# A change to a kernel

A Trainium2 kernel in raw Bass. Each change is traced through the code before it is run; then its result is given, and at the end why.

## The inputs

From the reference program:

~~~python
kernel_name = 'mk_cond_seq_d4_seqx_r4_8f9353'
~~~

The reference program's inputs, by name, type and shape:

~~~text
x: float32 [8, 512, 256]
cond_2048: float32 [8, 512]
itok_S_0_1023: int32 [512]
mask_BxSx1_fk1: float32 [8, 512, 1]
mask_BxS_ff1: float32 [8, 512]
L0_cond_ln_w: float32 [256]
L0_cond_ln_b: float32 [256]
L0_cond_Wq: float32 [256, 256]
L0_cond_bq: float32 [256]
L0_cond_Wk: float32 [256, 256]
L0_cond_bk: float32 [256]
L0_cond_Wv: float32 [256, 256]
L0_cond_bv: float32 [256]
L0_cond_W_emb: float32 [512, 512]
L0_cond_b_emb: float32 [512]
L0_cond_ln2_w: float32 [256]
L0_cond_ln2_b: float32 [256]
L0_cond_W_out: float32 [256, 256]
L0_cond_b_out: float32 [256]
L1_cond_ln_g: float32 [256]
L1_cond_ln_b: float32 [256]
L1_cond_ada_w: float32 [768, 512]
L1_cond_ada_b: float32 [768]
L1_cond_in_proj_w: float32 [1024, 256]
L1_cond_conv_w: float32 [512, 4]
L1_cond_conv_b: float32 [512]
L1_cond_x_proj_w: float32 [96, 512]
L1_cond_dt_proj_w: float32 [512, 64]
L1_cond_dt_proj_b: float32 [512]
L1_cond_A_log: float32 [512, 16]
L1_cond_D_param: float32 [512]
L1_cond_out_proj_w: float32 [256, 512]
L2_cond_norm_w: float32 [256]
L2_cond_norm_b: float32 [256]
L2_cond_q_w: float32 [256, 256]
L2_cond_q_b: float32 [256]
L2_cond_k_w: float32 [256, 256]
L2_cond_k_b: float32 [256]
L2_cond_v_w: float32 [256, 256]
L2_cond_v_b: float32 [256]
L2_cond_emb_w: float32 [512, 512]
L2_cond_emb_b: float32 [512]
L2_cond_sb_norm_w: float32 [256]
L2_cond_sb_norm_b: float32 [256]
L2_cond_out_w: float32 [256, 256]
L2_cond_out_b: float32 [256]
L3_cond_W_ada: float32 [512, 768]
L3_cond_b_ada: float32 [768]
L3_cond_gamma: float32 [256]
L3_cond_beta: float32 [256]
L3_cond_W_in: float32 [256, 1024]
L3_cond_conv_w: float32 [512, 1, 4]
L3_cond_conv_b: float32 [512]
L3_cond_W_xp: float32 [512, 96]
L3_cond_W_dt: float32 [64, 512]
L3_cond_b_dt: float32 [512]
L3_cond_A_log: float32 [512, 16]
L3_cond_D_param: float32 [512]
L3_cond_W_out: float32 [512, 256]
~~~

## The kernel

This version passes the check below. Parts that the changes do not touch are left out, as marked.

~~~python
from contextlib import ExitStack
import numpy as np
import concourse.bass as bass
from concourse import mybir
F32 = mybir.dt.float32
I32 = mybir.dt.int32
BF16 = mybir.dt.bfloat16
ALU = mybir.AluOpType
ACT = mybir.ActivationFunctionType
AX = mybir.AxisListType
P = 128
B, T, D = 8, 512, 256
TB = T // P
DH = D // P
# ... lines 15 to 20 left out
DI = 512
JB = DI // P
N = 16
R = 64
XD = R + 2 * N
TAPS = 4
# ... lines 27 to 40 left out
NVEC = _at
# ... lines 42 to 45 left out
def vec(tile, name):
    a, n = VEC_LAYOUT[name]
    return tile[:, a:a + n]
class Chain:
    def __init__(self, eng, sem, per, b):
        self.eng, self.sem, self.per, self.base, self.n = eng, sem, per, b * per, 0
# ... lines 52 to 69 left out
def linear_attention(nc, io, keep):
    with ExitStack() as ctx:
        sb = lambda name, shape: ctx.enter_context(nc.sbuf_tensor("l0_" + name, shape, F32))
        sems = Semaphores(nc, ctx)
        sem = lambda name: sems("l0_" + name)
        pb = lambda name: ctx.enter_context(nc.psum_tensor("l0_" + name, [P, 2, T], F32))
        vecs, ident, ones, eps, coef = (keep[k] for k in ("vecs", "ident", "ones", "eps", "coef"))
# ... lines 77 to 88 left out
        x_in = sb("x_in", [P, 2, TB, D])
        xn = sb("xn", [P, TB, D])
        xnT = sb("xnT", [P, DH, T])
        stats, moments, rstd = sb("stats", [P, TB, 6]), sb("moments", [P, TB, 2]), sb("rstd", [P, TB])
# ... lines 93 to 105 left out
        w_in, x_ld, heads_ok, stored = sem("w_in"), [sem("x_ld_even"), sem("x_ld_odd")], sem("heads_ok"), keep["x1_stored"]
        moments_ok, rstd_ok, xn_ok, xn_tr, xnT_ok = sem("moments"), sem("rstd"), sem("xn"), sem("xn_tr"), sem("xnT")
# ... lines 108 to 117 left out
        st_ok, qmax_ok, qsum_ok, qinv_ok, kinv_ok, st2_ok, ln_a, ln_b = (
            sem("st"), sem("qmax"), sem("qsum"), sem("qinv"), sem("kinv"), sem("st2"), sem("ln_a"), sem("ln_b"))
# ... lines 120 to 139 left out
        with nc.Block("layer0") as block:
# ... lines 141 to 327 left out
            def _(act):
# ... lines 329 to 335 left out
                def ln_rstd(b, mom, mom_ok, out, step, ok):
                    act.wait_ge(mom_ok, b + 1)
                    act.activation(out[:], mom[:, :, 1], ACT.Ln, bias=eps[:]).then_inc(step, 1)
                    act.wait_ge(step, b + 1)
                    act.activation(out[:], out[:], ACT.Exp, scale=-0.5).then_inc(ok, 1)
# ... lines 341 to 347 left out
                def body(b, p, has_prev, has_next):
# ... lines 349 to 351 left out
                    for h in range(DH):
                        last = act.activation(xnT[:, h, :], ps_t[:, h, :], ACT.Identity, scale=vec(vecs, "L0_ln_w")[:, h:h + 1],
                                              bias=vec(vecs, "L0_ln_b")[:, h:h + 1])
# ... lines 355 to 392 left out
            def _(pe):
# ... lines 394 to 409 left out
                def cond_turn(name):
                    for part in range(2 * DH):
                        first = part if name in ("L0", "L2") else (part + DH) % (2 * DH)
# ... lines 413 to 500 left out
UNITS = N * JB
DA_RING, DBU_RING, H_RING = 8, 3, 16
SUM_LAG = 9
EXP_LN = "natural_log_exp_and_others"
CREDIT = 8
# ... lines 506 to 512 stand in the diff
    if s >= DBU_RING:
        return DBU_RING
    return next(d for d in range(1, UNITS + 1) if d > s and dbu_slot(s - d + UNITS) == dbu_slot(s))
def h_slot(s):
    return s % H_RING
def mamba(nc, io, keep, layer, src, dst, gathered):
    pre = f"l{layer}_"
    L = f"L{layer}"
    li = STYLE.index(L)
    with ExitStack() as ctx:
        sb = lambda name, shape, dt=F32: ctx.enter_context(nc.sbuf_tensor(pre + name, shape, dt))
        sems = Semaphores(nc, ctx)
        sem = lambda name: sems(pre + name)
        vecs, ident, eps, coef = (keep[k] for k in ("vecs", "ident", "eps", "coef"))
        w_in, w_x, w_dt, w_out = sb("w_in", [P, DH, 2 * DI]), sb("w_x", [P, JB, XD]), sb("w_dt", [R, DI]), sb("w_out", [P, JB, D])
        gate = sb("gate", [P, 2, D])
        a_neg = sb("a_neg", [P, JB * N])
        x_in = sb("x_in", [P, TB, D])
        stats, moments, rstd = sb("stats", [P, TB, 6]), sb("moments", [P, TB, 2]), sb("rstd", [P, TB])
        modT = sb("modT", [P, DH, T])
        conv_in = sb("conv_in", [P, JB, T + TAPS - 1])
        work = sb("work", [P, JB, T])
        u = sb("u", [P, JB, T])
        z = sb("z", [P, 2, TB, DI])
        x_dbl = sb("x_dbl", [XD, 2, T])
        dt_in = conv_in[:, :, TAPS - 1:]
        dt = sb("dt", [P, 2, JB, T])
        duT = sb("duT", [P, 2, TB, DI])
        b_tok = sb("b_tok", [P, 2, TB, N])
# ... lines 542 to 548 stand in the diff
        res = sb("res", [P, TB, D])
        x_loads = TB if gathered else 1
        res_steps = OUT_PARTS
        idx = idx_x = y_rows = None
        if gathered:
# ... lines 554 to 556 left out
        ps_y = ctx.enter_context(nc.psum_tensor(pre + "ps_y", [P, JB, T], F32))
        ps_dbu = ctx.enter_context(nc.psum_tensor(pre + "ps_dbu", [P, DBU_RING, T], F32))
        misc = ctx.enter_context(nc.psum_tensor(pre + "misc", [P, T], F32))
        w_ld, a_exp_ok, pad_ok, x_ld, idx_ld, idx_ok = sem("w_ld"), sem("a_exp"), sem("pad"), sem("x_ld"), sem("idx_ld"), sem("idx_ok")
        mom_ok, rstd_ok, xn_ok, xn_tr, mod_ok = sem("mom"), sem("rstd"), sem("xn"), sem("xn_tr"), sem("mod")
        in_mm, xc_ok, conv_ok, z_ok, u_ok, xd_mm, xd_ok, b_tr, b_ok = (
            sem("in_mm"), sem("xc"), sem("conv"), sem("z"), sem("u"), sem("xd_mm"), sem("xd"), sem("b_tr"), sem("b"))
        dt_mm, dti_ok, ln_ok, dt_ok, du_ok, duT_tr, duT_ok = (
            sem("dt_mm"), sem("dti"), sem("ln"), sem("dt"), sem("du"), sem("duT_tr"), sem("duT"))
# ... lines 566 to 576 stand in the diff
        def first(b):
            return isinstance(b, int) and b == 0
        def early(b):
            return isinstance(b, int) and b < 2
        def bank(b, use, i=0):
            if not first(b):
                return misc[:]
            if use in ("x", "dt", "du"):
# ... lines 585 to 590 stand in the diff
            with eng.Fori(0, 2) as two:
                body(two * 2 + 1, 1, True, True, True)
                body(two * 2 + 2, 0, True, True, True)
            body(B - 3, (B - 3) % 2, True, True, True)
            body(B - 2, (B - 2) % 2, True, True, False)
            body(B - 1, (B - 1) % 2, True, False, False)
        passed_v, passed_p = sem("passed_v"), sem("passed_p")
        with nc.Block(f"layer{layer}") as block:
            @block.sync
            def _(sp):
# ... lines 601 to 603 left out
                def load_x(b):
                    if not gathered:
                        if not first(b):
                            sp.wait_ge(xn_tr, b * DH)
                        sp.dma_start(x_in[:], rows_of(src, b)).then_inc(x_ld, 16)
# ... lines 609 to 617 left out
                def gate_load(b, p):
                    if not early(b):
                        sp.wait_ge(og_ok, b * OUT_PARTS - OUT_PARTS)
                    sp.dma_start(gate[:, p, :], io["gates"][(0 if layer == 1 else 1), bass.ds(b, 1), :].to_broadcast([P, D])).then_inc(gate_ld, 16)
                def res_load(b):
                    sp.wait_ge(stored, b * 16 + 16)
                    sp.dma_start(res[:], rows_of(src, b)).then_inc(res_ld, 16)
                def out(b):
# ... lines 626 to 645 stand in the diff
                    gate_load(b, p)
                def y_store(b, p, tp):
                    sp.wait_ge(og_ok, b * OUT_PARTS + tp + 1)
                    sp.dma_start(y_dram[p][tp * 2 * P:(tp + 1) * 2 * P, :].rearrange("(k p) d -> p k d", p=P), og[:, tp, :, :]).then_inc(y_st, 16)
                sp.sem_inc(stored, 16)
                sp.sem_inc(y_st, 16)
                load_x(0)
                for tile, name in ((w_in, "w_in"), (w_x, "w_x"), (w_dt, "w_dt"), (w_out, "w_out")):
# ... lines 654 to 666 left out
            @block.scalar
            def _(act):
                act.preload_act_table_set(EXP_LN)
                act.activation(a_neg[:], vec(vecs, L + "_A_log"), ACT.Exp).then_inc(a_exp_ok, 1)
                act.wait_ge(a_ok, 1)
# ... lines 672 to 684 stand in the diff
                                   bias=coef[:, li, 1, half, bass.ds(b, 1)]).then_inc(mod_ok, 1)
                def x_part(b, j):
                    act.wait_ge(in_mm, b * JB + j + 1)
                    act.activation(conv_in[:, j, TAPS - 1:], bank(b, "x", j), ACT.Copy).then_inc(xc_ok, 1)
                def z_part(b, p, t):
                    act.wait_ge(z_mm, b * TB + t + 1)
# ... lines 691 to 697 stand in the diff
                        act.wait_ge(sum_ok, b * UNITS - UNITS + JB + H_RING)
                    act.activation(u[:], work[:], ACT.Silu).then_inc(u_ok, 1)
                def silu_z(b, p):
                    act.wait_ge(z_ok, b * TB + TB)
                    act.activation(z[:, p, :, :], z[:, p, :, :], ACT.Silu).then_inc(zs_ok, 1)
                def turned(b, j):
                    act.wait_ge(y_tr, b * JB + j + 1)
                    act.activation(y[:, j, :], misc[:], ACT.Copy).then_inc(yd_ok, 1)
                def xd(b, p):
                    act.wait_ge(xd_mm, b + 1)
# ... lines 708 to 717 stand in the diff
                def softplus_log(b, j):
                    act.wait_ge(dt_exp, b * JB + j + 1)
                    act.activation(work[:, j, :], work[:, j, :], ACT.Ln, bias=1.0).then_inc(ln_ok, 1)
                def du_tok(b, p, t):
# ... lines 722 to 745 stand in the diff
                        act.wait_ge(scan_ok, b * UNITS + s + 1 - DA_RING + CREDIT)
                        act.activation(dA[:, s % DA_RING, :], dt[:, p, j, :], ACT.Exp, scale=a_neg[:, j * N + n:j * N + n + 1]).then_inc(da_ok, 1)
                        if n + 1 < N:
                            if j == 0:
                                act.wait_ge(dbu_ok, b * UNITS + n * JB + CREDIT)
# ... lines 751 to 770 stand in the diff
            @block.vector
            def _(dve):
                dve.memset(conv_in[:, :, 0:TAPS - 1], 0.0).then_inc(pad_ok, 1)
                dve.sem_inc(scan_ok, CREDIT)
# ... lines 775 to 796 stand in the diff
                        dve.wait_ge(xc_ok, b * JB + j + 1)
                        if j == 0 and not first(b):
                            dve.wait_ge(dt_ok, b * JB)
# ... lines 800 to 811 stand in the diff
                def y_gate(b, p, j):
                    dve.wait_ge(sum_ok, b * UNITS + UNITS - JB + j + 1 + H_RING)
                    if j == 0:
                        dve.wait_ge(out_mm, b * OUT_PARTS + 1)
                        dve.wait_ge(zs_ok, b + 1)
                    dve.tensor_tensor(y[:, j, :].rearrange("p (t c) -> p t c", c=P), ps_y[:, j, :].rearrange("p (t c) -> p t c", c=P),
                                      z[:, p, :, j * P:(j + 1) * P], ALU.mult).then_inc(y_ok, 1)
                def out_gate(b, p, tp):
                    dve.wait_ge(out_mm, b * OUT_PARTS + tp + 2)
                    dve.wait_ge(res_ok, b * res_steps + CREDIT)
                    if tp == 0:
                        dve.wait_ge(gate_ld, b * 16 + 16)
# ... lines 824 to 837 stand in the diff
                            post_step(s, b - 1, 1 - p)
                        dve.wait_ge(da_ok, b * UNITS + s + 1)
                        dve.wait_ge(dbu_ok, b * UNITS + s + 1 + CREDIT)
                        dve.wait_ge(sum_ok, b * UNITS + s + 1)
# ... lines 842 to 850 stand in the diff
                for j in range(JB):
                    y_gate(B - 1, (B - 1) % 2, j)
                for s in range(UNITS):
                    post_step(s, B - 1, (B - 1) % 2)
            @block.gpsimd
            def _(pool):
# ... lines 857 to 860 left out
                def next_rows(b):
                    pool.wait_ge(xn_tr, b * DH)
                    pool.sem_inc(passed_p, 1)
                    pool.tensor_scalar(idx_x[:], idx_x[:], float(T), None, ALU.add).then_inc(idx_ok, 1)
                def gather_x(b, t):
                    if t == 0 and not first(b):
                        pool.wait_ge(idx_ok, b)
                        pool.sem_inc(passed_p, 1)
                    pool.indirect_dma_start(x_in[:, t, :], None, src[:, :], bass.IndirectOffsetOnAxis(ap=idx_x[:, t:t + 1], axis=0)).then_inc(x_ld, 16)
# ... lines 870 to 880 stand in the diff
                        pool.wait_ge(res_ld, b * 16 + 16)
                    pool.tensor_tensor(res[:, 2 * tp:2 * tp + 2, :], res[:, 2 * tp:2 * tp + 2, :], og[:, tp, :, :], ALU.add).then_inc(res_ok, 1)
                def gather_y(b, p, t):
                    if t == 0:
                        pool.wait_ge(y_st, b * OUT_PARTS * 16 + OUT_PARTS * 16 + 16)
                        pool.wait_ge(res_ok, b * OUT_PARTS + CREDIT)
                        pool.sem_inc(passed_p, 1)
                    pool.indirect_dma_start(y_rows[:, t, :], None, y_dram[p], bass.IndirectOffsetOnAxis(ap=idx[:, t:t + 1], axis=0)).then_inc(yr_ld, 16)
                def residual_rows(b, tp):
                    pool.wait_ge(yr_ld, (b * TB + TB) * 16)
                    if tp == 0:
                        pool.wait_ge(res_ld, b * 16 + 16)
                    pool.tensor_tensor(res[:, 2 * tp:2 * tp + 2, :], res[:, 2 * tp:2 * tp + 2, :], y_rows[:, 2 * tp:2 * tp + 2, :], ALU.add).then_inc(res_ok, 1)
# ... lines 894 to 924 stand in the diff
                        gather_y(B - 1, (B - 1) % 2, t)
                    for tp in range(OUT_PARTS):
                        residual_rows(B - 1, tp)
                else:
                    for tp in range(OUT_PARTS):
                        residual(B - 1, tp)
            @block.tensor
            def _(pe):
# ... lines 933 to 935 left out
                def xn_half(b, half):
                    pe.wait_ge(xn_ok, b + 1)
                    if first(b):
                        pass
                    elif half:
# ... lines 941 to 987 stand in the diff
                        last = pe.matmul(bank(b, "xd")[0:XD, :], w_x[:, k, :], u[:, k, :], start=(k == 0), stop=(k == JB - 1), skip_group_check=True)
                    if half:
                        last.then_inc(xd_mm, 1)
                def b_turn(b, p):
                    pe.wait_ge(xd_ok, b + 1)
                    for t in range(TB):
                        last = pe.transpose(misc[:, t * XD:(t + 1) * XD], x_dbl[:, p, t * P:(t + 1) * P], ident[0:XD, 0:XD])
                    last.then_inc(b_tr, 1)
                def dt_proj(b, p, j):
                    if first(b):
                        pass
# ... lines 999 to 1016 stand in the diff
                def out_proj(b, t):
                    tp, i = t // 2, t % 2
                    if i:
# ... lines 1020 to 1058 stand in the diff
                        if s >= SUM_LAG:
                            sum_states(b, s - SUM_LAG)
                        elif has_post:
                            sum_states(b - 1, UNITS - SUM_LAG + s)
                        if j == 0:
                            pe.wait_ge(dub_ok, b * N + n + 1)
                        pe.wait_ge(scan_ok, b * UNITS + s + 1 - dbu_back(s) + CREDIT)
# ... lines 1066 to 1080 stand in the diff
                for j in range(JB):
                    y_turn(B - 1, j, False)
                for t in range(TB):
                    out_proj(B - 1, t)
        sems.clear(f"layer{layer}_clear")
# ... lines 1086 to 1098 left out
def softmax_attention(nc, io, keep):
    with ExitStack() as ctx:
        sb = lambda name, shape, dt=F32: ctx.enter_context(nc.sbuf_tensor("l2_" + name, shape, dt))
        sems = Semaphores(nc, ctx)
        sem = lambda name: sems("l2_" + name)
        vecs, ident, ones, eps, coef = (keep[k] for k in ("vecs", "ident", "ones", "eps", "coef"))
# ... lines 1105 to 1109 left out
        x_in = sb("x_in", [P, TB, D])
        xnT = sb("xnT", [P, DH, T])
        stats, moments, rstd = sb("stats", [P, TB, 6]), sb("moments", [P, TB, 2]), sb("rstd", [P, TB])
# ... lines 1113 to 1129 left out
        ps_y = ctx.enter_context(nc.psum_tensor("l2_ps_y", [P, T], F32))
# ... lines 1131 to 1133 left out
        w_ld, fill_ok, mask_ok, mask_p1, mask_p2, mask_p3, mask_st = (
            sem("w_ld"), sem("fill"), sem("mask"), sem("mask_p1"), sem("mask_p2"), sem("mask_p3"), sem("mask_st"))
        x_ld, mom_ok, rstd_ok, xn_ok, xn_tr, xnT_ok = sem("x_ld"), sem("mom"), sem("rstd"), sem("xn"), sem("xn_tr"), sem("xnT")
# ... lines 1137 to 1139 left out
        s_mm, smax_ok, m_tr, m1_ok, mr_ok, m2p_ok, m3_ok, exp_mm, exp_ok, pv_ok, yt_ok, y_tr, y_ok, inv_ok = (
# ... lines 1141 to 1145 left out
        st_ok, ln_a, ln_b, passed, passed_p = sem("st"), sem("ln_a"), sem("ln_b"), sem("passed"), sem("passed_p")
# ... lines 1147 to 1153 left out
        def first(b):
            return isinstance(b, int) and b == 0
# ... lines 1156 to 1167 left out
        with nc.Block("layer2") as block:
            @block.sync
            def _(sp):
                sp.sem_inc(stored, 16)
                def load_x(b):
                    if not first(b):
                        sp.wait_ge(xn_tr, b * DH)
                    sp.dma_start(x_in[:], rows_of(io["x2"], b)).then_inc(x_ld, 16)
# ... lines 1176 to 1286 left out
                def ln_stats(b, t2):
                    if t2 == 0:
                        dve.wait_ge(x_ld, b * 16 + 16)
                    for t in (2 * t2, 2 * t2 + 1):
                        last = dve.bn_stats(stats[:, t, :], x_in[:, t, :])
                    if t2:
                        last.then_inc(st_ok, 1)
                def ln_moments(b):
                    dve.wait_ge(st_ok, b + 1)
                    dve.sem_inc(passed, 1)
                    for t in range(TB):
                        last = dve.bn_aggr(moments[:, t, :], stats[:, t, :])
                    last.then_inc(mom_ok, 1)
                def ln_apply(b, t2):
                    if t2 == 0:
                        dve.wait_ge(rstd_ok, b + 1)
                    for t in (2 * t2, 2 * t2 + 1):
                        last = dve.tensor_scalar(x_in[:, t, :], x_in[:, t, :], moments[:, t, 0:1], rstd[:, t:t + 1], ALU.subtract, ALU.mult)
                    if t2:
                        last.then_inc(xn_ok, 1)
# ... lines 1307 to 1447 left out
                def ln_rstd(b, mom, mom_sem, out, step, ok):
                    act.wait_ge(mom_sem, b + 1)
                    act.activation(out[:], mom[:, :, 1], ACT.Ln, bias=eps[:]).then_inc(step, 1)
                    act.wait_ge(step, b + 1)
                    act.activation(out[:], out[:], ACT.Exp, scale=-0.5).then_inc(ok, 1)
# ... lines 1453 to 1533 left out
                def xn_half(b, h):
                    pe.wait_ge(xn_ok, b + 1)
                    take(halves[h], xnT_ok, b * DH + h + 1)
                    for t in range(TB):
                        last = pe.transpose(halves[h][:, t * P:(t + 1) * P], x_in[:, t, h * P:(h + 1) * P], ident[:])
                    last.then_inc(xn_tr, 1)
# ... lines 1540 to 1686 left out
def build(nc, io):
    with ExitStack() as ctx:
        sb = lambda name, shape: ctx.enter_context(nc.sbuf_tensor(name, shape, F32))
        keep = {
            "vecs": sb("vecs", [P, NVEC]),
            "ident": sb("ident", [P, P]),
# ... lines 1693 to 1695 left out
            "x1_stored": [ctx.enter_context(nc.semaphore(f"x1_stored_{p}")) for p in ("even", "odd")],
# ... lines 1697 to 1708 left out
    vecs = np.zeros((P, NVEC), np.float32)
# ... lines 1710 to 1775 left out
~~~

## The check

Each version is built for the chip and then run in the instruction-level simulator with its race detector on. The run must end, and the outputs must be finite and agree with the reference within bounds. A version can fail by a data race, a semaphore race, a deadlock, NaN or inf, wrong values, a read of memory that it has not written, or a refusal by the build. The simulator fills memory that was never written with NaN and refuses most reads of bytes that still belong to an earlier tile. The race detector takes semaphore waits and drains, with what follows from them, as order. Queue order serves between TensorE's matmuls and transposes, except in the row-tile case below; on another engine it does not order a compute instruction's write after an earlier compute instruction's read, whatever the distance. It also counts as data races, when nothing orders them, two engines on one PSUM bank and 32-partition quadrant, reads included; two matmuls from different row tiles of one tiling mode into one bank and quadrant; and two Pool instructions in which different Q7 cores both read or both write the same 16 partitions, the cores being counted from each operand's start partition. A wait on an engine's compute instruction covers its earlier compute instructions. Most reads of SBUF or PSUM bytes last written under another tensor's name are refused, padding included.

## Change 1, to the kernel above

~~~diff
--- before.py
+++ after.py
@@ -506,7 +506,7 @@
 C_GROUP = 4
 C_LOADS = N // C_GROUP
 OUT_PARTS = TB // 2
-PREP_V = 1 + JB * (TAPS - 1)
+PREP_V = JB * (TAPS - 1)
 def dbu_slot(s):
     return s % DBU_RING
 def dbu_back(s):
@@ -542,7 +542,8 @@
         c_all = sb("c_all", [P, 2, C_GROUP, T])
         dub = sb("dub", [P, 2, TB, DI])
         dA = sb("dA", [P, DA_RING, T])
-        shift = sb("shift", [P, TB])
+        shift, neg_rstd = sb("shift", [P, TB]), sb("neg_rstd", [P, TB])
+        diag_d = sb("diag_d", [P, JB, P])
         h = sb("h", [P, H_RING, T])
         y = sb("y", [P, JB, T])
         og = sb("og", [P, 2, 2, D])
@@ -566,11 +567,11 @@
         c_st, c_ld = sem("c_st"), [sem("c_ld0"), sem("c_ld1")]
         dub_ok, da_ok, dbu_ok, scan_ok, hc_ok, sum_ok = (
             sem("dub"), sem("da"), sem("dbu"), sem("scan"), sem("hc"), sem("sum"))
-        z_mm, zs_ok, skip_ok, y_tr, yd_ok = sem("z_mm"), sem("zs"), sem("skip"), sem("y_tr"), sem("yd")
+        z_mm, zs_ok, y_tr, yd_ok = sem("z_mm"), sem("zs"), sem("y_tr"), sem("yd")
         y_ok, out_mm, og_ok, res_ld, res_ok, stored, y_st, yr_ld = (
             sem("y"), sem("out_mm"), sem("og"), sem("res_ld"), sem("res"), sem("stored"), sem("y_st"), sem("yr_ld"))
-        gate_ld, prep_v, ln_step, dt_exp, a_ok, shift_ok = (
-            sem("gate_ld"), sem("prep_v"), sem("ln_step"), sem("dt_exp"), sem("a_ok"), sem("shift"))
+        gate_ld, prep_v, ln_step, dt_exp, a_ok, dtr_ok, shift_ok, diag_ok, st_ok = (
+            sem("gate_ld"), sem("prep_v"), sem("ln_step"), sem("dt_exp"), sem("a_ok"), sem("dtr"), sem("shift"), sem("diag_d"), sem("st"))
         def rows_of(ap, b):
             return ap[bass.ds(b * T, T), :].rearrange("(k p) d -> p k d", p=P)
         y_dram = (io["y_even"], io["y_odd"])
@@ -585,6 +586,8 @@
                 return ps_y[:, i, :]
             if use == "xn":
                 return ps_dbu[:, i, :]
+            if use == "z":
+                return (ps_dbu[:, 2, :], misc[:], ps_dbu[:, 0, :], ps_dbu[:, 1, :])[i]
             return ps_dbu[:, 2, :] if use == "xd" else misc[:]
         def batches(eng, body):
             body(0, 0, False, True, True)
@@ -626,20 +629,21 @@
                     sp.wait_ge(res_ok, b * res_steps + res_steps + CREDIT)
                     sp.dma_start(rows_of(dst, b), res[:]).then_inc(stored, 16)
                 def body(b, p, has_post, has_prep, has_far):
+                    if has_far:
+                        load_x(b + 2)
                     if has_post:
                         res_load(b - 1)
                     c_load(b, p, 2)
-                    if has_far:
-                        load_x(b + 2)
                     c_load(b, p, 3)
                     if has_prep:
                         c_out(b + 1, 1 - p)
+                    if has_post and gathered:
+                        for tp in range(OUT_PARTS):
+                            y_store(b - 1, 1 - p, tp)
+                    if has_prep:
                         sp.wait_ge(c_st, b * 16 + 32)
                         c_load(b + 1, 1 - p, 0)
                     if has_post:
-                        if gathered:
-                            for tp in range(OUT_PARTS):
-                                y_store(b - 1, 1 - p, tp)
                         out(b - 1)
                     if has_prep:
                         c_load(b + 1, 1 - p, 1)
@@ -672,13 +676,17 @@
                 def ln_rstd(b):
                     act.wait_ge(mom_ok, b + 1)
                     act.activation(rstd[:], moments[:, :, 1], ACT.Ln, bias=eps[:]).then_inc(ln_step, 1)
-                    act.wait_ge(ln_step, b + 1)
-                    act.activation(rstd[:], rstd[:], ACT.Exp, scale=-0.5).then_inc(rstd_ok, 1)
-                def ln_apply(b):
-                    act.wait_ge(shift_ok, b + 1)
-                    for t in range(TB):
+                    act.wait_ge(ln_step, b * 2 + 1)
+                    act.activation(rstd[:], rstd[:], ACT.Exp, scale=-0.5).then_inc(ln_step, 1)
+                    act.wait_ge(ln_step, b * 2 + 2)
+                    act.activation(neg_rstd[:], rstd[:], ACT.Copy, scale=-1.0).then_inc(rstd_ok, 1)
+                def ln_apply(b, part):
+                    if part == 0:
+                        act.wait_ge(shift_ok, b + 1)
+                    for t in (2 * part, 2 * part + 1):
                         last = act.activation(x_in[:, t, :], x_in[:, t, :], ACT.Identity, scale=rstd[:, t:t + 1], bias=shift[:, t:t + 1])
-                    last.then_inc(xn_ok, 1)
+                    if part:
+                        last.then_inc(xn_ok, 1)
                 def mod(b, half):
                     act.wait_ge(xn_tr, b * DH + half + 1)
                     act.activation(modT[:, half, :], bank(b, "xn", half), ACT.Identity, scale=coef[:, li, 0, half, bass.ds(b, 1)],
@@ -691,7 +699,7 @@
                     if t == 0:
                         if not early(b):
                             act.wait_ge(y_ok, b * JB - JB)
-                    act.activation(z[:, p, t, :], misc[:], ACT.Copy).then_inc(z_ok, 1)
+                    act.activation(z[:, p, t, :], bank(b, "z", t), ACT.Copy).then_inc(z_ok, 1)
                 def silu_u(b):
                     act.wait_ge(conv_ok, b * JB + JB)
                     if not first(b):
@@ -708,10 +716,9 @@
                     if not early(b):
                         act.wait_ge(c_st, b * 16 - 16)
                     act.activation(x_dbl[:, p, :], bank(b, "xd")[0:XD, :], ACT.Copy).then_inc(xd_ok, 1)
-                def dt_raw(b, j):
-                    act.wait_ge(dt_mm, b * JB + j + 1)
-                    act.activation(dt_in[:, j, :], bank(b, "dt", j), ACT.Identity, bias=vec(vecs, L + "_dt_b")[:, j:j + 1])
-                    act.activation(work[:, j, :], bank(b, "dt", j), ACT.Abs, bias=vec(vecs, L + "_dt_b")[:, j:j + 1]).then_inc(dti_ok, 1)
+                def softplus_abs(b, j):
+                    act.wait_ge(dtr_ok, b * JB + j + 1)
+                    act.activation(work[:, j, :], dt_in[:, j, :], ACT.Abs).then_inc(dti_ok, 1)
                 def softplus_exp(b, j):
                     act.wait_ge(dti_ok, b * JB + j + 1)
                     act.activation(work[:, j, :], work[:, j, :], ACT.Exp, scale=-1.0).then_inc(dt_exp, 1)
@@ -722,24 +729,31 @@
                     act.wait_ge(duT_tr, b * TB + t + 1)
                     act.activation(duT[:, p, t, :], bank(b, "du", t), ACT.Copy).then_inc(duT_ok, 1)
                 def prep_step(s, b, p):
-                    if s == 3: ln_rstd(b)
-                    if s == 6: ln_apply(b)
-                    if s in (10, 12): mod(b, (s - 10) // 2)
-                    if s in (14, 18, 22, 26): x_part(b, (s - 14) // 4)
-                    if s == 36: xd(b, p)
-                    if s in (40, 42, 44, 46): dt_raw(b, (s - 40) // 2)
+                    if s in (3, 6, 9, 12): x_part(b, (s - 3) // 3)
+                    if s == 33: xd(b, p)
+                    if s in (40, 42, 44, 46): softplus_abs(b, (s - 40) // 2)
                     if s in (41, 43, 45, 47): softplus_exp(b, (s - 41) // 2)
                     if s in (42, 44, 46, 48): softplus_log(b, (s - 42) // 2)
+                    if first(b):
+                        if s in (13, 14, 15, 16): z_part(b, p, s - 13)
+                    elif s in (45, 47, 49, 51): z_part(b, p, (s - 45) // 2)
                     if s in (57, 59, 61, 63): du_tok(b, p, (s - 57) // 2)
+                def far_step(s, b):
+                    if s == 31: ln_rstd(b)
+                    if s in (36, 37): ln_apply(b, s - 36)
+                    if s in (53, 55): mod(b, (s - 53) // 2)
                 def scale_rows(p, n, t):
                     return act.activation(dub[:, n % 2, t, :], duT[:, p, t, :], ACT.Copy, scale=b_tok[:, p, t, n:n + 1])
+                def first_rows(b, p, t):
+                    act.wait_ge(duT_ok, b * TB + t + 1)
+                    if t == 0:
+                        act.wait_ge(b_ok, b + 1)
+                        if not first(b):
+                            act.wait_ge(dbu_ok, b * UNITS - JB + CREDIT)
+                    last = scale_rows(p, 0, t)
+                    if t == TB - 1:
+                        last.then_inc(dub_ok, 1)
                 def body(b, p, has_post, has_prep, has_far):
-                    act.wait_ge(duT_ok, b * TB + TB)
-                    act.wait_ge(b_ok, b + 1)
-                    act.wait_ge(dbu_ok, b * UNITS - JB + CREDIT)
-                    for t in range(TB):
-                        last = scale_rows(p, 0, t)
-                    last.then_inc(dub_ok, 1)
                     act.wait_ge(dt_ok, b * JB + JB)
                     for s in range(UNITS):
                         n, j = s // JB, s % JB
@@ -751,20 +765,31 @@
                             last = scale_rows(p, n + 1, j)
                             if j == TB - 1:
                                 last.then_inc(dub_ok, 1)
-                        if s in (1, 3, 5, 7): z_part(b, p, s // 2)
-                        if has_post and s in (16, 20, 24, 28): turned(b - 1, (s - 16) // 4)
-                        if s == 32:
+                        if has_post and s in (14, 16, 18, 20): turned(b - 1, (s - 14) // 2)
+                        if s == 28:
                             if has_prep:
                                 silu_u(b + 1)
                             silu_z(b, p)
                             act.preload_act_table_set(EXP_LN)
+                        if has_far: far_step(s, b + 2)
                         if has_prep:
                             prep_step(s, b + 1, 1 - p)
-                for s in range(UNITS):
-                    if s == 32:
-                        silu_u(0)
-                        act.preload_act_table_set(EXP_LN)
-                    prep_step(s, 0, 0)
+                            if n + 1 == N: first_rows(b + 1, 1 - p, j)
+                def opening():
+                    ln_rstd(0)
+                    for part in range(2):
+                        ln_apply(0, part)
+                    for half in range(DH):
+                        mod(0, half)
+                    for s in range(UNITS):
+                        if s == 28:
+                            silu_u(0)
+                            act.preload_act_table_set(EXP_LN)
+                        far_step(s, 1)
+                        prep_step(s, 0, 0)
+                    for t in range(TB):
+                        first_rows(0, 0, t)
+                opening()
                 batches(act, body)
                 for j in range(JB):
                     turned(B - 1, j)
@@ -775,22 +800,22 @@
                 dve.wait_ge(pad_ok, 1)
                 dve.wait_ge(a_exp_ok, 1)
                 dve.tensor_scalar(a_neg[:], a_neg[:], -1.0, None, ALU.mult).then_inc(a_ok, 1)
-                def ln_stats_half(b):
-                    dve.wait_ge(x_ld, (b + 1) * 16 * x_loads)
-                    for t in range(TB // 2):
-                        dve.bn_stats(stats[:, t, :], x_in[:, t, :])
-                def ln_stats(b):
-                    for t in range(TB // 2, TB):
+                for j in range(JB):
+                    last = dve.tensor_scalar(diag_d[:, j, :], ident[:], vec(vecs, L + "_D")[:, j:j + 1], None, ALU.mult)
+                last.then_inc(diag_ok, 1)
+                def ln_stats(b, part):
+                    if part == 0:
+                        dve.wait_ge(x_ld, (b + 1) * 16 * x_loads)
+                    for t in (2 * part, 2 * part + 1):
                         last = dve.bn_stats(stats[:, t, :], x_in[:, t, :])
-                    last.then_inc(prep_v, 1)
-                    dve.wait_ge(prep_v, b * PREP_V + 1)
+                    if part:
+                        last.then_inc(st_ok, 1)
+                def ln_moments(b):
+                    dve.wait_ge(st_ok, b + 1)
                     dve.sem_inc(passed_v, 1)
                     for t in range(TB):
                         last = dve.bn_aggr(moments[:, t, :], stats[:, t, :])
                     last.then_inc(mom_ok, 1)
-                def ln_shift(b):
-                    dve.wait_ge(rstd_ok, b + 1)
-                    dve.scalar_tensor_tensor(shift[:], moments[:, :, 0], -1.0, rstd[:], ALU.mult, ALU.mult).then_inc(shift_ok, 1)
                 def tap(b, j, k):
                     wcol = VEC_LAYOUT[L + "_conv_w"][0] + j * TAPS
                     if k == 0:
@@ -800,12 +825,15 @@
                         dve.tensor_scalar(work[:, j, :], conv_in[:, j, 0:T], vecs[:, wcol:wcol + 1],
                                           vec(vecs, L + "_conv_b")[:, j:j + 1], ALU.mult, ALU.add).then_inc(prep_v, 1)
                     else:
-                        dve.wait_ge(prep_v, b * PREP_V + 1 + j * (TAPS - 1) + k)
+                        dve.wait_ge(prep_v, b * PREP_V + j * (TAPS - 1) + k)
                         dve.scalar_tensor_tensor(work[:, j, :], conv_in[:, j, k:k + T], vecs[:, wcol + k:wcol + k + 1], work[:, j, :],
                                                  ALU.mult, ALU.add).then_inc(prep_v if k < TAPS - 1 else conv_ok, 1)
                 def b_copy(b, p):
                     dve.wait_ge(b_tr, b + 1)
                     dve.tensor_copy(b_tok[:, p, :, :], misc[:, 0:TB * XD].rearrange("p (t c) -> p t c", c=XD)[:, :, R:R + N]).then_inc(b_ok, 1)
+                def dt_raw(b, j):
+                    dve.wait_ge(dt_mm, b * JB + j + 1)
+                    dve.tensor_scalar(dt_in[:, j, :], bank(b, "dt", j), vec(vecs, L + "_dt_b")[:, j:j + 1], None, ALU.add).then_inc(dtr_ok, 1)
                 def softplus_sum(b, p, j):
                     dve.wait_ge(ln_ok, b * JB + j + 1)
                     dve.scalar_tensor_tensor(dt[:, p, j, :], dt_in[:, j, :], 0.0, work[:, j, :], ALU.max, ALU.add).then_inc(dt_ok, 1)
@@ -824,14 +852,15 @@
                     dve.tensor_tensor(og[:, tp, :, :], misc[:].rearrange("p (k d) -> p k d", d=D),
                                       gate[:, p:p + 1, :].to_broadcast([P, 2, D]), ALU.mult).then_inc(og_ok, 1)
                 def prep_step(s, b, p):
-                    if s == 0: ln_stats_half(b)
-                    if s == 1: ln_stats(b)
-                    if s == 4: ln_shift(b)
-                    if 15 <= s < 15 + JB * TAPS: tap(b, (s - 15) // TAPS, (s - 15) % TAPS)
-                    if s == 37: b_copy(b, p)
-                    if s in (44, 46, 48, 50): softplus_sum(b, p, (s - 44) // 2)
+                    if 9 <= s < 9 + JB * TAPS: tap(b, (s - 9) // TAPS, (s - 9) % TAPS)
+                    if s == 34: b_copy(b, p)
+                    if s in (36, 38, 40, 42): dt_raw(b, (s - 36) // 2)
+                    if s in (43, 45, 47, 49): softplus_sum(b, p, (s - 43) // 2)
+                def far_step(s, b):
+                    if s in (25, 26): ln_stats(b, s - 25)
+                    if s == 27: ln_moments(b)
                 def post_step(s, b, p):
-                    if s in (49, 52): out_gate(b, p, (s - 49) // 3)
+                    if s in (24, 28): out_gate(b, p, (s - 24) // 4)
                 def body(b, p, has_post, has_prep, has_far):
                     for s in range(UNITS):
                         if has_post:
@@ -842,9 +871,15 @@
                         dve.tensor_tensor_scan(h[:, h_slot(s), :], dA[:, s % DA_RING, :], ps_dbu[:, dbu_slot(s), :],
                                                0.0, ALU.mult, ALU.add).then_inc(scan_ok, 1)
                         if has_post and s in (5, 6, 7, 8): y_gate(b - 1, 1 - p, s - 5)
+                        if has_far:
+                            far_step(s, b + 2)
                         if has_prep:
                             prep_step(s, b + 1, 1 - p)
+                for part in range(2):
+                    ln_stats(0, part)
+                ln_moments(0)
                 for s in range(UNITS):
+                    far_step(s, 1)
                     prep_step(s, 0, 0)
                 dve.wait_ge(w_ld, 16 * 4)
                 batches(dve, body)
@@ -870,11 +905,9 @@
                 def dt_u(b, p, j):
                     pool.wait_ge(dt_ok, b * JB + j + 1)
                     pool.tensor_tensor(dt_in[:, j, :], dt[:, p, j, :], u[:, j, :], ALU.mult).then_inc(du_ok, 1)
-                def skip_term(b, j):
-                    pool.wait_ge(xd_mm, b + 1)
-                    pool.wait_ge(du_ok, b * JB + j + 1)
-                    pool.sem_inc(passed_p, 1)
-                    pool.tensor_scalar(u[:, j, :], u[:, j, :], vec(vecs, L + "_D")[:, j:j + 1], None, ALU.mult).then_inc(skip_ok, 1)
+                def ln_shift(b):
+                    pool.wait_ge(rstd_ok, b + 1)
+                    pool.tensor_tensor(shift[:], moments[:, :, 0], neg_rstd[:], ALU.mult).then_inc(shift_ok, 1)
                 def residual(b, tp):
                     pool.wait_ge(og_ok, b * OUT_PARTS + tp + 1)
                     if tp == 0:
@@ -894,31 +927,32 @@
                 def body(b, p, has_post, has_prep, has_far):
                     for s in range(UNITS):
                         if gathered and has_far:
-                            if s == 16: next_rows(b + 2)
-                            if s in (18, 20, 22, 24): gather_x(b + 2, (s - 18) // 2)
+                            if s == 4: next_rows(b + 2)
+                            if s in (6, 8, 10, 12): gather_x(b + 2, (s - 6) // 2)
                         if gathered and has_post:
-                            if s in (56, 57, 58, 59): gather_y(b - 1, 1 - p, s - 56)
-                            if s in (62, 63): residual_rows(b - 1, s - 62)
+                            if s in (40, 41, 42, 43): gather_y(b - 1, 1 - p, s - 40)
+                            if s in (53, 58): residual_rows(b - 1, (s - 53) // 5)
                         if has_post:
-                            if not gathered and s in (51, 54): residual(b - 1, (s - 51) // 3)
+                            if not gathered and s in (34, 37): residual(b - 1, (s - 34) // 3)
+                        if has_far and s == 32: ln_shift(b + 2)
                         n, j = s // JB, s % JB
                         if s % (C_GROUP * JB) == 0:
                             g = n // C_GROUP
                             pool.wait_ge(c_ld[g % 2], b * 32 + (g // 2) * 16 + 16)
                         pool.wait_ge(scan_ok, b * UNITS + s + 1 + CREDIT)
                         pool.tensor_tensor(h[:, h_slot(s), :], h[:, h_slot(s), :], c_all[:, (n // C_GROUP) % 2, n % C_GROUP, :], ALU.mult).then_inc(hc_ok, 1)
-                        if has_prep and s in (44, 46, 48, 50): dt_u(b + 1, 1 - p, (s - 44) // 2)
-                        if has_prep and s in (52, 53, 54, 55): skip_term(b + 1, s - 52)
+                        if has_prep and s in (43, 45, 47, 49): dt_u(b + 1, 1 - p, (s - 43) // 2)
                 if gathered:
                     for t in range(TB):
                         gather_x(0, t)
+                ln_shift(0)
+                if gathered:
                     next_rows(1)
                     for t in range(TB):
                         gather_x(1, t)
+                ln_shift(1)
                 for j in range(JB):
                     dt_u(0, 0, j)
-                for j in range(JB):
-                    skip_term(0, j)
                 batches(pool, body)
                 if gathered:
                     for t in range(TB):
@@ -941,47 +975,48 @@
                         pe.wait_ge(mod_ok, b * DH + 1)
                     else:
                         pe.wait_ge(z_ok, b * TB)
+                        pe.wait_ge(b_ok, b)
                     for t in range(TB):
                         last = pe.transpose(bank(b, "xn", half)[:, t * P:(t + 1) * P], x_in[:, t, half * P:(half + 1) * P], ident[:])
                     last.then_inc(xn_tr, 1)
-                def in_proj(b, e, after_post):
+                def in_proj(b, e):
                     if e == 0:
                         pe.wait_ge(mod_ok, b * DH + DH)
-                    elif first(b):
-                        pass
-                    elif after_post:
-                        pe.wait_ge(yd_ok, (b - 2) * JB + e)
-                    else:
+                    elif not first(b):
                         pe.wait_ge(xc_ok, b * JB + e)
                     for k in range(DH):
                         last = pe.matmul(bank(b, "x", e), w_in[:, k, e * P:(e + 1) * P], modT[:, k, :], start=(k == 0), stop=(k == DH - 1))
                     last.then_inc(in_mm, 1)
                 def z_proj(b, t):
-                    if t == 0:
-                        pe.wait_ge(duT_ok, b * TB + TB)
+                    if first(b):
+                        pass
+                    elif t == 0:
+                        pe.wait_ge(dtr_ok, b * JB + JB)
                     else:
                         pe.wait_ge(z_ok, b * TB + t)
                     for k in range(DH):
-                        last = pe.matmul(misc[:], modT[:, k, t * P:(t + 1) * P], w_in[:, k, DI:2 * DI], start=(k == 0), stop=(k == DH - 1))
+                        last = pe.matmul(bank(b, "z", t), modT[:, k, t * P:(t + 1) * P], w_in[:, k, DI:2 * DI], start=(k == 0), stop=(k == DH - 1))
                     last.then_inc(z_mm, 1)
                 def y_turn(b, j, x_too):
                     pe.wait_ge(y_ok, b * JB + j + 1)
-                    if x_too:
-                        pe.wait_ge(xc_ok, (b + 2) * JB + j + 1)
-                    elif j:
+                    if j:
                         pe.wait_ge(yd_ok, b * JB + j)
+                    elif x_too:
+                        pe.wait_ge(xc_ok, (b + 2) * JB + JB)
                     elif isinstance(b, int) and b == B - 1:
                         pe.wait_ge(og_ok, b * OUT_PARTS)
                     else:
-                        pe.wait_ge(z_ok, b * TB + 2 * TB)
+                        pe.wait_ge(duT_ok, (b + 1) * TB + TB)
                     for t in range(TB):
                         last = pe.transpose(misc[:, t * P:(t + 1) * P], y[:, j, t * P:(t + 1) * P], ident[:])
                     last.then_inc(y_tr, 1)
                 def x_proj(b, half, after_post):
                     if half == 0:
                         pe.wait_ge(u_ok, b + 1)
+                        if first(b):
+                            pe.wait_ge(z_ok, 1)
                         if after_post:
-                            pe.wait_ge(yd_ok, b * JB - JB)
+                            pe.wait_ge(og_ok, b * OUT_PARTS - OUT_PARTS)
                         else:
                             pe.wait_ge(xc_ok, b * JB + JB)
                     for k in (2 * half, 2 * half + 1):
@@ -999,18 +1034,18 @@
                     elif j == 0:
                         pe.wait_ge(b_ok, b + 1)
                     else:
-                        pe.wait_ge(dti_ok, b * JB + j)
+                        pe.wait_ge(dtr_ok, b * JB + j)
                     pe.matmul(bank(b, "dt", j), w_dt[:, j * P:(j + 1) * P], x_dbl[0:R, p, :], start=True, stop=True).then_inc(dt_mm, 1)
-                def du_turn(b, t, after_post):
+                def du_turn(b, t, before_far):
                     pe.wait_ge(du_ok, b * JB + JB)
                     if first(b):
                         pass
                     elif t:
                         pe.wait_ge(duT_ok, b * TB + t)
-                    elif after_post:
-                        pe.wait_ge(og_ok, b * OUT_PARTS - OUT_PARTS)
+                    elif before_far:
+                        pe.wait_ge(mod_ok, (b + 1) * DH + DH)
                     else:
-                        pe.wait_ge(dti_ok, b * JB + JB)
+                        pe.wait_ge(z_ok, b * TB + TB)
                     for j in range(JB):
                         last = pe.transpose(bank(b, "du", t)[:, j * P:(j + 1) * P], dt_in[:, j, t * P:(t + 1) * P], ident[:])
                     last.then_inc(duT_tr, 1)
@@ -1020,39 +1055,41 @@
                         pass
                     elif tp:
                         pe.wait_ge(og_ok, b * OUT_PARTS + tp)
-                    elif isinstance(b, int) and b >= B - 2:
-                        pe.wait_ge(yd_ok, b * JB + JB)
                     else:
                         pe.wait_ge(yd_ok, b * JB + JB)
-                        pe.wait_ge(dti_ok, b * JB + 3 * JB)
                     for k in range(JB):
                         last = pe.matmul(misc[:, i * D:(i + 1) * D], y[:, k, t * P:(t + 1) * P], w_out[:, k, :], start=(k == 0), stop=(k == JB - 1),
                                          skip_group_check=True)
                     if i:
                         last.then_inc(out_mm, 1)
-                def prep_step(s, b, p, after_post):
-                    if first(b) and s == 10:
-                        pe.wait_ge(w_ld, 16 * 4)
-                    if s in (9, 11): xn_half(b, (s - 9) // 2)
-                    if s in (12, 16, 20, 24): in_proj(b, (s - 12) // 4, after_post)
-                    if s in (34, 35): x_proj(b, s - 34, after_post)
-                    if s == 37: b_turn(b, p)
-                    if s in (39, 41, 43, 45): dt_proj(b, p, (s - 39) // 2)
-                    if s in (56, 58, 60, 62): du_turn(b, (s - 56) // 2, after_post)
-                def add_turned(j, src, start, stop):
-                    for t in range(TB):
-                        last = pe.matmul(ps_y[:, j, t * P:(t + 1) * P], src[:, t * P:(t + 1) * P], ident[:], is_transpose=True,
-                                         start=(start and t == 0), stop=stop, skip_group_check=True)
-                    return last
+                def prep_step(s, b, p, after_post, before_far):
+                    if s in (1, 4, 7, 10): in_proj(b, (s - 1) // 3)
+                    if first(b):
+                        if s in (11, 12, 13, 14): z_proj(b, s - 11)
+                    elif s in (44, 46, 48, 50): z_proj(b, (s - 44) // 2)
+                    if s in (30, 31): x_proj(b, s - 30, after_post)
+                    if s == 34: b_turn(b, p)
+                    if s in (36, 38, 40, 42): dt_proj(b, p, (s - 36) // 2)
+                    if s in (56, 58, 60, 62): du_turn(b, (s - 56) // 2, before_far)
+                def far_step(s, b):
+                    if s in (52, 54): xn_half(b, (s - 52) // 2)
+                def skip_term(b, j):
+                    if not first(b):
+                        pe.wait_ge(y_ok, b * JB - JB + j + 1)
+                    elif j == 0:
+                        pe.wait_ge(diag_ok, 1)
+                    for t in range(TB):
+                        pe.matmul(ps_y[:, j, t * P:(t + 1) * P], u[:, j, t * P:(t + 1) * P], diag_d[:, j, :], start=(t == 0), stop=False,
+                                  skip_group_check=True)
                 def sum_states(b, s):
                     n, j = s // JB, s % JB
                     if n == 0:
-                        if not first(b):
-                            pe.wait_ge(y_ok, b * JB - JB + j + 1)
-                        pe.wait_ge(skip_ok, b * JB + j + 1)
-                        add_turned(j, u[:, j, :], True, False)
+                        skip_term(b, j)
                     pe.wait_ge(hc_ok, b * UNITS + s + 1 + CREDIT)
-                    add_turned(j, h[:, h_slot(s), :], False, n == N - 1).then_inc(sum_ok, 1)
+                    for t in range(TB):
+                        last = pe.matmul(ps_y[:, j, t * P:(t + 1) * P], h[:, h_slot(s), t * P:(t + 1) * P], ident[:], is_transpose=True,
+                                         start=False, stop=(n == N - 1), skip_group_check=True)
+                    last.then_inc(sum_ok, 1)
                 def body(b, p, has_post, has_prep, has_far):
                     for s in range(UNITS):
                         n, j = s // JB, s % JB
@@ -1066,15 +1103,20 @@
                         for t in range(TB):
                             last = pe.transpose(ps_dbu[:, dbu_slot(s), t * P:(t + 1) * P], dub[:, n % 2, t, j * P:(j + 1) * P], ident[:])
                         last.then_inc(dbu_ok, 1)
-                        if s in (0, 2, 4, 6): z_proj(b, s // 2)
-                        if has_post and s in (14, 18, 22, 26):
-                            y_turn(b - 1, (s - 14) // 4, has_prep)
-                        if has_post and s in (47, 48, 50, 51):
-                            out_proj(b - 1, (47, 48, 50, 51).index(s))
+                        if has_post and s in (13, 15, 17, 19):
+                            y_turn(b - 1, (s - 13) // 2, has_prep)
+                        if has_post and s in (21, 22, 25, 26):
+                            out_proj(b - 1, (21, 22, 25, 26).index(s))
+                        if has_far:
+                            far_step(s, b + 2)
                         if has_prep:
-                            prep_step(s, b + 1, 1 - p, has_post)
+                            prep_step(s, b + 1, 1 - p, has_post, has_far)
+                for half in range(DH):
+                    xn_half(0, half)
+                pe.wait_ge(w_ld, 16 * 4)
                 for s in range(UNITS):
-                    prep_step(s, 0, 0, False)
+                    far_step(s, 1)
+                    prep_step(s, 0, 0, False, True)
                 batches(pe, body)
                 for s in range(UNITS - SUM_LAG, UNITS):
                     sum_states(B - 1, s)
~~~

### Trace

1. Hunks in diff order.
   - `PREP_V` goes from 13 to 12.
   - New tiles `neg_rstd` (16 B) and `diag_d` (2048 B); semaphores `dtr_ok`, `diag_ok`, `st_ok` in, `skip_ok` out.
   - `bank` gains "z".
   - SP: `load_x` moves first, `y_store` moves before `c_load(b+1,..,0)`.
   - ACT: `ln_step` rises 2 per batch, `ln_apply` is split, z moves to prep, `first_rows` moves into the previous body, LN runs two batches ahead.
   - DVE: diagonal build, `st_ok`, `dt_raw`, new step numbers.
   - Pool: `ln_shift` in, `skip_term` out.
   - PE: `misc` users reordered, skip term becomes a matmul with `diag_d`.

2. LN chain. Counts for b=0: Ln gives `ln_step` 1, Exp gives 2, and the waits are `b*2+1` and `b*2+2`; for b=7 they are 15 and 16. `rstd_ok` sits on the `neg_rstd` write, so Pool's wait covers Exp too, and `moments` is covered through `mom_ok`. `shift` = mean × (−rstd) in two SBUF inputs, legal on Pool. Can Ln(b+1) overwrite `rstd` while the apply of b still reads it? Ln waits `mom_ok`, which follows `x_ld`, which follows `xn_tr`, which follows `xn_ok` of b. The same chain protects `stats`, `moments`, `shift` and `neg_rstd`.

3. `prep_v`. Each j increments for k=0,1,2, so 3×4=12 per batch. Tap (b=1,j=0,k=1) waits 13, exactly its own predecessor. `ln_stats` no longer touches this semaphore.

4. `misc` inside a middle body b, in PE order.
   - `in_proj(b+1,0)` at s=1 waits only `mod_ok`. Could `du_tok(b,3)` still be reading the bank? PE at s=0 waited `dub_ok` ≥ b*N+1, incremented by `first_rows(b,..,3)`, which waited `duT_ok` for t=3. Covered.
   - `y_turn(b-1,0)` at 13 waits `xc_ok` (b+1)*4+4, the last `x_part`. Later j wait `yd_ok`.
   - `out_proj` at 21 waits all four `yd_ok`; at 25 waits `og_ok` of tp 0.
   - `x_proj(b+1)` at 30 waits `og_ok` = 2b, both gates of b−1.
   - `b_turn` waits `xd_ok`, `dt_proj` 0 waits `b_ok`, later ones `dtr_ok`; DVE is the only reader of that bank's dt now.
   - `z_proj` 0 waits `dtr_ok` all four, then `z_ok`.
   - `xn_half(b+2,0)` waits `z_ok` (b+2)*4; half 1 waits `mod_ok`.
   - `du_turn(b+1,0)` waits `mod_ok` (b+2)*2+2.

5. Ends of that rotation. Body 6 has no far part: `du_turn(7,0)` takes `z_ok` 32. Body 7 has no prep: `y_turn(6,0)` waits `duT_ok` 32. The tail waits `og_ok` 14 before `y_turn(7,0)`. Each names the latest reader.

6. Opening banks. `z_proj(0,t)` uses dbu 2, misc, dbu 0, dbu 1. dbu 0 and 1 held xn for `mod(0,*)`; `in_proj(0,0)` waited `mod_ok` 2. `x_proj(0)` returns to dbu 2 behind `z_ok` 1. `b_turn(0)` reuses misc behind `xd_ok`, after all z copies on ACT. `xn_half(1,0)` in misc waits `z_ok` 4 and `b_ok` 1. `du_turn(0)` overwrites ps_y banks read by `dt_raw(0)`: it waits `du_ok`, behind `dt_ok`, after `dt_raw` on DVE.

7. Skip term. out[time, channel] = sum over k of u[k,time]·diag[k,channel] = u·D, the same layout as the transposed h. `start` at t=0 clears the bank's bits; t=1..3 find clear columns and overwrite; the h transposes are fp32 with start False, so they add. The Trainium skill's PSUM page states this clearing by bank, and its never-accumulating case names only 1- and 2-byte transposes. The previous reader `y_gate(b-1,j)` is waited by `y_ok`. For b=0, `diag_ok` covers `diag_d`, and `dub_ok` covers `du_tok(0)`.

8. `u`. The removed Pool step took its `xd_mm` and `du_ok` waits with it. `silu_u(b+1)` waits `sum_ok` b*64+4+16, so units 0..3 and the skip matmuls are complete. `dt_u(b)` precedes batch b's `hc_ok` on Pool, which those sums waited. `skip_term` reads u after `x_proj` waited `u_ok`.

9. `dub`, `duT`, `z`, `modT`. `first_rows(b+1,..,0)` at s=60 writes slot 0 after `dbu_ok` 64b+60+8, hence after unit 59, the last reader of n=14. du_tok steps 57, 59, 61, 63 precede rows 60..63, the last by call order. `dub_ok` still rises 16 per batch. `z_part(b+1)` waits `y_ok` 4b, so `y_gate(b-1)` is done with that parity. `mod(b+2)` overwrites `modT` after `xn_tr`, which follows `z_proj(b+1)` on PE.

10. `conv_in` and `work`. `dt_raw` overwrites `conv_in` after the taps: `dt_mm` follows `xd_ok`, after `silu_u` waited `conv_ok`. `softplus_abs` overwrites `work` after `silu_u` read it: `dtr_ok` reaches back through `x_proj` to `u_ok`. Pool's `dt_u` write follows `dt_ok`, behind the ACT read. The next `x_part` waits `in_mm`, issued after `du_turn`.

11. Is there a cycle? PE 30 needs DVE 28, which needs PE 26. ACT 33 needs PE 31; DVE 34 needs PE 34, which needs ACT 33 and scan 31. ACT 36 needs Pool 32, which needs ACT 31, which needs DVE 27. Pool 40 (gathered) needs `y_store`, behind `c_out(b+1)` (ACT 33) and `og_ok` (DVE 28). PE 52, ACT 53, PE 54, ACT 55, PE 56 run forward, and `du_ok` comes from Pool 49. No printed cycle.

12. Opening liveness. ACT at s=31 needs batch 1's x before `xd(0)` at 33. Pool issues `gather_x(1)` after `xn_tr` 2 only. In the ungathered layer SP's `load_x(1)` is in lines left out; were it behind `c_out(0)`, that would hang, but no printed line shows so.

13. Space. The printed mamba tiles, with `y_rows` taken as [P,TB,D] (4096 B) and the two index tiles 32 B, come to about 209,408 B against about 212,800. The `keep` tiles need NVEC and `coef`, both left out, so the total cannot be formed.

14. Semaphore sharing. `y_store(b)` waits `og_ok` of b, whose gates wait `res_ok` of b−1, after `gather_y(b-1)` passed. `gate_load(b+1)` follows `out(b)`. `load_x` waits `xn_tr`. No wait can be met by a later batch's increments.

15. Weighing. No printed line yields a fault. The riskiest new access is `in_proj(b+1,0)` into `misc` after `du_tok(b,3)`, closed by `pe.wait_ge(dub_ok, b * N + n + 1)`. What remains open is hidden: the opening SP order and the last bytes of SBUF. The forecast is a pass.

Verdict before the run: it passes the check (chance of passing: 77 in 100).

### Result

The version passed the check. It also gave the right result on a Trainium2 chip.

## Why change 1 passed

A near version failed with a data race:

~~~text
PsumBankConflict: PSUM bank conflict (core 0): PE WRITE(l1_misc) and the earlier DVE READ(l1_misc) both use PSUM bank 7, partitions 0-31, and nothing orders them: the earlier instruction is DVE instruction #368 and engine PE is only synchronized with DVE instructions through #367.
Prior Instruction I-3744 : DVE TensorCopy wait:S[l1_b_tr]>=1 out=[dt.float32@l1_b_tok_set:[[128, 128], [1, 64]]] in=[dt.float32@l1_misc_set+64:[[512, 128], [96, 4], [1, 16]]]  update:S[l1_b]++1
[cut]
~~~

From that version to this one:

~~~diff
--- before.py
+++ after.py
@@ -976,4 +976,5 @@
                     else:
                         pe.wait_ge(z_ok, b * TB)
+                        pe.wait_ge(b_ok, b)
                     for t in range(TB):
                         last = pe.transpose(bank(b, "xn", half)[:, t * P:(t + 1) * P], x_in[:, t, half * P:(half + 1) * P], ident[:])
~~~

The easiest place to break is batch 1's first use of `misc`. The change moves `xn_half(1, 0)` into the opening, at s = 52, and `bank(1, "xn")` is `misc`.

Batch 0 gives unusual cover. Its dt and du banks are in `ps_y`, and `dt_proj` takes the `first(b)` branch past `pe.wait_ge(b_ok, b + 1)`. Its z products came before `b_turn`, so `pe.wait_ge(z_ok, b * TB)` orders the ACT copies but not the later DVE read in `b_copy(0)`. `du_turn(0)` comes only at s = 56. The line that closes the gap is `pe.wait_ge(b_ok, b)`, which needs 1 for b = 1.

The near version differs by that line alone. Its message names PE WRITE(l1_misc) against DVE instruction #368, I-3744, a TensorCopy into `l1_b_tok` with `S[l1_b_tr]>=1`, so batch 0's `b_copy`. PE was synchronized only through #367. The PE instruction is not identified; `xn_half(1, 0)` is likely.

For later batches `dt_proj` 0 waits `b_ok` and `z_proj` waits `dtr_ok`, so the new line adds nothing. The deciding rule, stated by the PSUM page and enforced by the message, is that two engines on one bank and quadrant must be ordered, reads included. The near version on a chip: not run.

The trace in hindsight. The forecast was right. Step 6 decided it: "`xn_half(1,0)` in misc waits `z_ok` 4 and `b_ok` 1". It records the wait but never says that `b_copy(0)` is the reader it covers, or that `z_ok` alone would not do. Step 15 ranked `in_proj(b+1,0)` as riskiest; its `dub_ok` wait does close that access, but the near version broke elsewhere. Steps 12 and 13 rested on left-out lines and an assumed `y_rows` shape. The result settles both doubts: the opening SP order does not hang and the tiles fit.

To carry over. When a pipeline stage is moved a batch earlier into a shared PSUM bank, list that bank's last reader separately for the peeled first batch, where other banks and skipped waits apply, and find a wait that covers each engine reading it.
